# A change to a kernel

A Trainium2 kernel in Tile for eight cores. Each change is traced through the code before it is run; then its result is given, and at the end why.

## The reference

~~~python
import numpy as np
import jax
import jax.numpy as jnp
def _softmax(x, axis=-1):
    return jax.nn.softmax(x, axis=axis)
def _gelu(x):
    return jax.nn.gelu(x, approximate=True)
def _silu(x):
    return jax.nn.silu(x)
def _sigmoid(x):
    return jax.nn.sigmoid(x)
def _layernorm(x, axis=-1, eps=1e-05):
    m = jnp.mean(x, axis=axis, keepdims=True)
    v = jnp.var(x, axis=axis, keepdims=True)
    return (x - m) / jnp.sqrt(v + eps)
def _scatter_add(tgt, idx, src, axis=0):
    return tgt.at[idx].add(src)
def _segment_sum(src, seg, n):
    return jax.ops.segment_sum(src, seg, n)
kernel_name = 'mk_pixart_resid_d1_seqx_r8_b65e8d'
def setup_float32(seed: int=0):
    np.random.seed(seed)
    _w = jnp.asarray
    def _rec_inputs():
        import jax
        import jax.numpy as jnp
        _rk = jax.random.key(0)
        x = 7.22e-05 + 1 * jax.random.normal(jax.random.fold_in(_rk, 1), (4, 512, 128), jnp.float32)
        _lenS = 512 - jax.random.randint(jax.random.fold_in(_rk, 7), (4,), 0, max(1, 512 // 4) + 1, jnp.int32)
        _lenS2 = 77 - jax.random.randint(jax.random.fold_in(_rk, 8), (4,), 0, max(1, 77 // 4) + 1, jnp.int32)
        _ctx_1024P = jax.random.normal(jax.random.fold_in(_rk, 11), (4, 16, 128), jnp.float32)
        _ctx_1024c = jax.random.dirichlet(jax.random.fold_in(_rk, 511), 0.3 * jnp.ones((16,), jnp.float32), (4, 77))
        _ctx_1024t = jnp.einsum('bsk,bkd->bsd', _ctx_1024c, _ctx_1024P)
        _ctx_1024t = _ctx_1024t * jax.lax.rsqrt(jnp.mean(jnp.square(_ctx_1024t)) + 1e-12) * 0.953939
        ctx_1024 = 4.13588e-05 + 0.999923 * (_ctx_1024t + 0.3 * jax.random.normal(jax.random.fold_in(_rk, 611), (4, 77, 128), jnp.float32))
        condB_tau = jax.random.uniform(jax.random.fold_in(_rk, 12), (4,), jnp.float32, 0.0, 1.45372)
        fside_BxS2_0 = 0.0088954 + 1.00633 * jax.random.normal(jax.random.fold_in(_rk, 13), (4, 77), jnp.float32)
        return (x, ctx_1024, condB_tau, fside_BxS2_0)
    x, ctx_1024, condB_tau, fside_BxS2_0 = _rec_inputs()
    def _L0_xcond_setup():
        import jax, jax.numpy as jnp
        import numpy as np
        D_MODEL = 128
        N_HEADS = 16
        key = jax.random.key(0)
        ks = jax.random.split(key, 16)
        B, L, S, D = (4, 256, 256, D_MODEL)
        inp = {'q': jax.random.normal(ks[0], (B, L, D), jnp.float32), 'k': jax.random.normal(ks[1], (B, S, D), jnp.float32), 'v': jax.random.normal(ks[2], (B, S, D), jnp.float32), 'tau': jax.random.uniform(ks[3], (B, 1), jnp.float32, 0.5, 1.5), 'delta': jax.random.normal(ks[4], (B, S), jnp.float32)}
        s = 1.0 / np.sqrt(D)
        inp['Wq'] = jax.random.normal(ks[5], (D, D), jnp.float32) * s
        inp['bq'] = jnp.zeros((D,), jnp.float32)
        inp['Wk'] = jax.random.normal(ks[6], (D, D), jnp.float32) * s
        inp['bk'] = jnp.zeros((D,), jnp.float32)
        inp['Wv'] = jax.random.normal(ks[7], (D, D), jnp.float32) * s
        inp['bv'] = jnp.zeros((D,), jnp.float32)
        inp['Wo'] = jax.random.normal(ks[8], (D, D), jnp.float32) * s
        inp['bo'] = jnp.zeros((D,), jnp.float32)
        return inp
    _L0_xcond_all = _L0_xcond_setup()
    _L0_xcond_in = {k: v for k, v in _L0_xcond_all.items() if k in ('Wq', 'bq', 'Wk', 'bk', 'Wv', 'bv', 'Wo', 'bo')}
    del _L0_xcond_all
    def _L0_ffn_setup():
        import jax, jax.numpy as jnp
        import numpy as np
        N_HEADS = 4
        key = jax.random.key(0)
        k1, k2, k3, k4 = jax.random.split(key, 4)
        dmodel, n_experts, expert_size = (128, 64, 128)
        B, S = (4, 256)
        x = jax.random.normal(k1, (B, S, dmodel), dtype=jnp.float32)
        expert_sel = jax.random.normal(k2, (n_experts, dmodel), dtype=jnp.float32) * dmodel ** (-0.5)
        keys = jax.random.normal(k3, (n_experts, dmodel, expert_size), dtype=jnp.float32) * dmodel ** (-0.5)
        values = jax.random.normal(k4, (n_experts, expert_size, dmodel), dtype=jnp.float32) * (n_experts * expert_size) ** (-0.5)
        return {'x': x, 'expert_sel': expert_sel, 'keys': keys, 'values': values}
    _L0_ffn_all = _L0_ffn_setup()
    _L0_ffn_in = {k: v for k, v in _L0_ffn_all.items() if k in ('expert_sel', 'keys', 'values')}
    del _L0_ffn_all
    return {'x': x, 'ctx_1024': ctx_1024, 'condB_tau': condB_tau, 'fside_BxS2_0': fside_BxS2_0, 'L0_xcond_Wq': _L0_xcond_in['Wq'], 'L0_xcond_bq': _L0_xcond_in['bq'], 'L0_xcond_Wk': _L0_xcond_in['Wk'], 'L0_xcond_bk': _L0_xcond_in['bk'], 'L0_xcond_Wv': _L0_xcond_in['Wv'], 'L0_xcond_bv': _L0_xcond_in['bv'], 'L0_xcond_Wo': _L0_xcond_in['Wo'], 'L0_xcond_bo': _L0_xcond_in['bo'], 'L0_ffn_expert_sel': _L0_ffn_in['expert_sel'], 'L0_ffn_keys': _L0_ffn_in['keys'], 'L0_ffn_values': _L0_ffn_in['values']}
def reference_float32(x, ctx_1024, condB_tau, fside_BxS2_0, L0_xcond_Wq, L0_xcond_bq, L0_xcond_Wk, L0_xcond_bk, L0_xcond_Wv, L0_xcond_bv, L0_xcond_Wo, L0_xcond_bo, L0_ffn_expert_sel, L0_ffn_keys, L0_ffn_values):
    import jax
    import jax.numpy as jnp
    def _L0_xcond_ref(q, k, v, tau, delta, Wq, bq, Wk, bk, Wv, bv, Wo, bo):
        import jax, jax.numpy as jnp
        import numpy as np
        D_MODEL = 128
        N_HEADS = 16
        B, L, D = q.shape
        S = k.shape[1]
        H = N_HEADS
        E = D // H
        qh = (q @ Wq.T + bq).reshape(B, L, H, E)
        kh = (k @ Wk.T + bk).reshape(B, S, H, E)
        vh = (v @ Wv.T + bv).reshape(B, S, H, E)
        scale = 1.0 / np.sqrt(E).astype(np.float32)
        scores = jnp.einsum('blhe,bshe->bhls', qh, kh)
        scores = scores * tau[:, None, None, :] + delta[:, None, None, :]
        a = jax.nn.softmax(scale * scores, axis=-1)
        out = jnp.einsum('bhls,bshd->blhd', a, vh).reshape(B, L, D)
        return out @ Wo.T + bo
    def _L0_ffn_ref(x, expert_sel, keys, values):
        import jax, jax.numpy as jnp
        import numpy as np
        N_HEADS = 4
        B, S, d = x.shape
        n_experts = keys.shape[0]
        xf = x.reshape(-1, d)
        N = xf.shape[0]
        logits = xf @ expert_sel.T
        sel = jax.nn.sigmoid(logits)
        sel_val, sel_idx = jax.lax.top_k(sel, N_HEADS)
        gates = jnp.zeros((N, n_experts), dtype=x.dtype)
        gates = gates.at[jnp.arange(N)[:, None], sel_idx].set(sel_val)
        h = jnp.einsum('nd,kde->nke', xf, keys)
        scores = jax.nn.relu(h) * gates[:, :, None]
        out = jnp.einsum('nke,kev->nv', scores, values)
        return out.reshape(B, S, -1)
    x = x + _L0_xcond_ref(_layernorm(x, axis=-1), ctx_1024, ctx_1024, condB_tau[:, None], fside_BxS2_0, L0_xcond_Wq, L0_xcond_bq, L0_xcond_Wk, L0_xcond_bk, L0_xcond_Wv, L0_xcond_bv, L0_xcond_Wo, L0_xcond_bo)
    x = x + _L0_ffn_ref(_layernorm(x, axis=-1), L0_ffn_expert_sel, L0_ffn_keys, L0_ffn_values)
    return x
_drawn_inputs = setup_float32
def setup_float32(seed=0):
    import zlib
    import numpy as np
    out = dict(_drawn_inputs(seed))
    spreads = {'L0_xcond_bq': (0.0, 0.283),
     'L0_xcond_bk': (0.0, 0.8),
     'L0_xcond_bv': (0.0, 0.1),
     'L0_xcond_bo': (0.0, 0.1)}
    factors = {}
    for name, (base, spread) in spreads.items():
        noise = np.random.default_rng([zlib.crc32(name.encode()), seed]).standard_normal(out[name].shape)
        drawn = base * np.exp(spread * noise) if base else spread * noise
        out[name] = jnp.asarray(drawn.astype(out[name].dtype))
    for name, factor in factors.items():
        out[name] = (out[name] * factor).astype(out[name].dtype)
    return out
def setup_inputs():
    return {k: jnp.asarray(v).astype(jnp.bfloat16) for k, v in setup_float32(0).items()}
def reference(**inputs):
    out = reference_float32(**{k: v.astype(jnp.float32) for k, v in inputs.items()})
    return jax.tree.map(lambda v: v.astype(jnp.bfloat16), out)
~~~

## The kernel

This version passes the check below.

~~~python
import math
import re
from contextlib import ExitStack
import concourse.tile as tile
from concourse import mybir, bass
from concourse.libnrt import PhysicalAddress, get_dma_mask_from_physical, logical_to_physical_core_id
BF = mybir.dt.bfloat16
F32 = mybir.dt.float32
ACT = mybir.ActivationFunctionType
OP = mybir.AluOpType
AX = mybir.AxisListType
BATCH = ("core_a", "core_b")
CORES = ("core_a", "core_b", "hbm")
NQ = 16
H0 = [0, 1, 3, 4, 5]
CR = [128, 128, 128, 128, 104]
SC = 1.0 / math.sqrt(8.0)
NS, NH = 6, 4
ORDER = """
11G 37D 1S 0G 5S 38D 41D 149D 40D 3S 48A 39G 89D 43D 150A 17S 151A 21S 19S f19 63P0 f1 61P1 9G 153D 7S 64D 62A 13G f6
65P2 90A 44D 15S 91A 152D 68P3 92D 154P4 66D 29G 27S 155D 49G 35S 47G 23S f3 71P5 45A 42D 46G 94P1 74P0 95A 75A 72D 67D
156P2 69A 157D 52G 53G 81P4 98P1 158P0 162P0 50G 96P5 25S 159A 55G 85P2 70D 160P1 163D 161D 99A 97A 73A 168P2 166P3
102P0 86A 169D 167D 164P3 103D 31S 100P1 165A 51G 101D 76P2 170P1 77D 172P3 171A 79P0 78D 175P0 108P1 173A 80A 93G 178P3
83P5 106P2 176A 179A 104P2 105A 57G 109D 174P3 177P 107D 180P 110P1 112P1 181D 113A 111D 84D 182D 115P0 183P0 116A 184D
118P3 185P2 119A 33S 187A 114P1 117P 87P 88G 186A 120P 189P3 121D 192A 122D 190P5 193A 195A 196A 194D 277P2 278D 301P1
297P0 123P0 325P3 124D 197A 321P2 298A 198D 125P3 82D 131P 199D 127A 200P2 326A 305P0 129P1 132A 322A 293P3 302D 201D
126D 220P1 202S 130P0 306D 134D 191P 133A 294A 236P2 204G 221D 317P0 212P3 135A 329P1 138D 237A 136A 213A 318D 205G
256P2 59G 330D 273P0 137A 139D 248P3 309P1 257A 140P4 274A 249D 281P2 310A 285P0 286N 289P3 282A 290A 141D 244P1 275D
276P 228P2 142S 279D 280P 229A 232P3 283D 284P 287D 291D 288P 264P0 245A 303D 233A 295D 292P 299D 208P2 296P 268P1 265A
209N 216P3 206G 307D 260P0 269A 300P 144G 304P 224P1 311D 214D 217N 225A 210D 211P 145G 313P2 146G 218D 222D 215P 207G
319D 308P 314A 333P3 219P 147G 223P 261A 312P 234D 226D 240P1 315D 227P 238D 316P 320P 331D 252P2 323D 230D 324P 241A
253N 231P 148G 235P 327D 328P 239P 242D 246D 250D 334A 254D 243P 247P 266G 332P 251P 258D 262D 335D 255P 259P 263P 336P
270D 267P 271P 337D 272D
"""
def input_shard_spec():
    return {
        "x": (BATCH, "hbm", None),
        "ctx_1024": (BATCH, None, None),
        "condB_tau": (BATCH,),
        "fside_BxS2_0": (BATCH, None),
        "L0_ffn_keys": (CORES, None, None),
        "L0_ffn_values": (CORES, None, None),
    }
class Op:
    def __init__(self, name, eng, fn, deps, lat, take, free, part, bank):
        self.name, self.eng, self.fn, self.lat, self.take, self.free, self.part, self.bank = name, eng, fn, lat, take, free, part, bank
        self.deps = [d for d in deps if d is not None]
def kernel(tc, ins, outs):
    nc = tc.nc
    out = outs[0]
    V, A, P, PL = nc.vector, nc.scalar, nc.tensor, nc.gpsimd
    ops = []
    def add(name, eng, dur, fn, deps=(), lat=None, take=None, free=None, part=None, ps=None):
        if isinstance(eng, dict):
            g = fn
        else:
            eng = {eng: dur}
            g = (lambda on: fn()) if fn else None
        bank = [b for b in [free if any(e != "NONE" for e in eng) else None, *(ps if isinstance(ps, list) else [ps])] if b]
        op = Op(name, eng, g, deps, lat, take, free, part, bank)
        op.index = len(ops)
        ops.append(op)
        return op
    with tc.sbuf_pool(name="sb", bufs=1) as sb, tc.psum_pool(name="psum", bufs=1) as psum, ExitStack() as stack:
        T = {}
        SLOT = [0]
        hb = [psum.tile([128, 512], F32, name=f"hb{i}") for i in range(4)]
        sm = [psum.tile([128, 512], F32, name=f"sm{i}") for i in range(3)]
        acc = psum.tile([128, 512], F32, name="acc")
        def hbank(name):
            T[name] = hb[SLOT[0]]
            return T[name]
        def sbank(name, dt=F32):
            k = SLOT[0]
            p = sm[k % 3][:, (k // 3) * 256:(k // 3 + 1) * 256]
            T[name] = p if dt == F32 else p.bitcast(dt)
            return T[name]
        def row(ap):
            return ap.rearrange("(a b) -> a b", a=1)
        xs = sb.tile([128, 2, 128], BF, name="xs")
        ctx = sb.tile([77, 128], BF, name="ctx")
        wraw = {n: sb.tile([128, 128], BF, name="w" + n) for n in "qkvo"}
        sel = sb.tile([64, 128], BF, name="sel")
        bor = sb.tile([1, 256], BF, name="bor")
        boc = sb.tile([128, 1], BF, name="boc")
        colt = sb.tile([64, 1], F32, name="colt")
        colk = sb.tile([64, 2], F32, name="colk")
        colq = sb.tile([64, 2], F32, name="colq")
        colv = sb.tile([128, 1], F32, name="colv")
        colo = sb.tile([128, 1], F32, name="colo")
        KA = sb.tile([73, 1256], BF, name="KA")
        mk = [sb.tile([128, 4, 128], BF, name=f"mk{h}") for h in range(2)]
        mvl = [sb.tile([128, 4, 128], BF, name=f"mvl{h}") for h in range(2)]
        kch = [sb.tile([128, 8, 4, 128], BF, name=f"kc{h}") for h in range(2)]
        vch = [sb.tile([128, 8, 4, 128], BF, name=f"vc{h}") for h in range(2)]
        ident = sb.tile([128, 128], BF, name="ident")
        cmat = sb.tile([128, 128], BF, name="cmat")
        psel = sb.tile([64, 2, 2, 8, 4], BF, name="psel")
        eps = sb.tile([128, 1], F32, name="eps")
        ones = sb.tile([128, 128], BF, name="ones")
        warm = sb.tile([128, 256], BF, name="warm")
        mask8 = sb.tile([64, 8], BF, name="mask8")
        hm = sb.tile([128, 5, 3], BF, name="hm")
        ctxF = sb.tile([128, 640], BF, name="ctxF")
        mask = sb.tile([64, 8, 77], BF, name="mask")
        VA = sb.tile([128, 2, 5, 3, 9], BF, name="VA")
        QA = sb.tile([73, 2, 2, 128], BF, name="QA")
        NM = sb.tile([128, 2, 2, 73], BF, name="NM")
        gath = sb.tile([128, 2, 8, 128], BF, name="gath")
        mv = sb.tile([128, 2, 2], F32, name="mv")
        rstd = sb.tile([128, 2], F32, name="rstd")
        xc = [sb.tile([128, 128], BF, name=f"xc{j}") for j in range(2)]
        xn = [sb.tile([128, 128], BF, name=f"xn{j}") for j in range(2)]
        st = sb.tile([128, 2, 6], F32, name="st")
        ctxT = sb.tile([128, 77], BF, name="ctxT")
        wT = {n: sb.tile([128, 128], BF, name="wT" + n) for n in "qkvo"}
        woC = sb.tile([128, 128], BF, name="woC")
        selT = sb.tile([128, 128], BF, name="selT")
        xnT = [sb.tile([128, 128], BF, name=f"xnT{j}") for j in range(2)]
        kb = [sb.tile([64, 77], BF, name=f"kb{g}") for g in range(2)]
        xcT = [sb.tile([128, 128], BF, name=f"xcT{j}") for j in range(2)]
        grow = [sb.tile([1, 64 * 128], BF, name=f"grow{j}") for j in range(2)]
        R = [[sb.tile([128, 512], BF, name=f"R{j}_{q}") for q in range(NQ)] for j in range(2)]
        osb = [sb.tile([128, 128], BF, name=f"osb{j}") for j in range(2)]
        def evac(name, dst, src, deps, n=128, bias=None, **kw):
            def f(on):
                d, s_ = dst(), src()
                if on == "ACT":
                    A.copy(d, s_) if bias is None else A.activation(d, s_, ACT.Identity, bias=bias)
                elif bias is None:
                    V.tensor_copy(d, s_)
                else:
                    V.tensor_scalar(d, s_, bias, None, OP.add)
            ta, td = 0.052 + n / 1200, n / 960
            if bias is not None:
                ta, td = ta + 0.09, td + 0.06
            return add(name, {"ACT": ta, "DVE": td}, None, f, deps, **kw)
        def ld(name, dst, src, dur=0.01, eng="SP"):
            e = {"SP": nc.sync, "POOL": PL}[eng]
            o = add("i_" + name, eng, 0.38 if eng == "SP" else 0.5, lambda: e.dma_start(out=dst, in_=src), lat=1.0)
            return add("l_" + name, "DMAQ", dur, None, [o])
        def transp(name, src, deps, n=128, m=128):
            def f():
                p = sbank(name, BF)
                P.transpose(p[0:m, 0:n], src, ident[0:n, 0:n])
            return add(name, "PE", 0.066, f, deps + [c_id], take="s")
        def f():
            PL.memset(eps[:], 1e-5)
            PL.memset(ident[:], 0.0)
            PL.affine_select(out=ident[:], in_=ident[:], compare_op=OP.not_equal, fill=1.0, base=0, pattern=[[-1, 128]],
                             channel_multiplier=1)
        c_id = add("c_id", "POOL", 0.75, f)
        l_x = ld("x", xs[:], ins["x"][0].rearrange("(p j) d -> p j d", j=2), 0.182)
        l_ctx = ld("ctx", ctx[:], ins["ctx_1024"][0], 0.11)
        l_wk = ld("wk", wraw["k"][:], ins["L0_xcond_Wk"][:], 0.182)
        l_wq = ld("wq", wraw["q"][:], ins["L0_xcond_Wq"][:], 0.182)
        l_bk = ld("bk", colk[:], ins["L0_xcond_bk"][:].rearrange("(g p) -> p g", g=2), eng="POOL")
        l_tau = ld("tau", colt[:], ins["condB_tau"][:].partition_broadcast(64), eng="POOL")
        l_bq = ld("bq", colq[:], ins["L0_xcond_bq"][:].rearrange("(g p) -> p g", g=2), eng="POOL")
        l_dl = ld("dl", KA[72:73, 0:1232].rearrange("a (h s) -> a h s", s=77),
                  ins["fside_BxS2_0"][:].unsqueeze(1).to_broadcast([1, 16, 77]))
        def ldw(name, dst, src, h):
            return ld(name, dst[:], ins[src][h * 4:h * 4 + 4].rearrange("k d e -> d k e"), 0.728)
        l_mk = [ldw("mk0", mk[0], "L0_ffn_keys", 0)]
        l_wv = ld("wv", wraw["v"][:], ins["L0_xcond_Wv"][:], 0.182)
        l_wo = ld("wo", wraw["o"][:], ins["L0_xcond_Wo"][:], 0.182)
        l_mk.append(ldw("mk1", mk[1], "L0_ffn_keys", 1))
        l_mv = [ldw("mv0", mvl[0], "L0_ffn_values", 0)]
        l_sel = ld("sel", sel[:], ins["L0_ffn_expert_sel"][:], 0.1)
        l_bv = ld("bv", colv[:], ins["L0_xcond_bv"][:].rearrange("(p a) -> p a", a=1), eng="POOL")
        l_boc = ld("boc", boc[:], ins["L0_xcond_bo"][:].rearrange("(p a) -> p a", a=1))
        l_bor = ld("bor", bor[:].rearrange("a (r d) -> a r d", r=2), row(ins["L0_xcond_bo"][:]).unsqueeze(1).to_broadcast([1, 2, 128]))
        l_mv.append(ldw("mv1", mvl[1], "L0_ffn_values", 1))
        add("c_warm", "DVE", 0.3, lambda: V.memset(warm[:], 0.5))
        c_gath = add("c_gath", "DVE", 1.3, lambda: V.memset(gath[:], 0.0))
        c_ones = add("c_ones", "POOL", 0.14, lambda: PL.memset(ones[:], 1.0))
        def f():
            with nc.allow_low_precision("a sum of zeros and one one"):
                V.tensor_reduce(mask8[:], ident[0:64, 0:64].rearrange("p (h i) -> p h i", i=8), AX.X, OP.add)
        c_m8 = add("c_m8", "DVE", 0.15, f, [c_id])
        c_qa = add("c_qa", "DVE", 0.35, lambda: V.tensor_copy(
            QA[64:73, :, :, :].rearrange("r j g t -> r (j g t)"), ident[64:73, 72:73].to_broadcast([9, 512])), [c_id])
        c_cm = add("c_cm", "DVE", 0.12, lambda: V.tensor_scalar(cmat[:], ident[:], -1.0 / 128, None, OP.add), [c_id])
        c_pad = add("c_pad", "DVE", 0.06, lambda: V.memset(KA[:, 1232:1256], 0.0))
        c_cp = add("c_cp", "DVE", 0.06, lambda: V.memset(ctxF[:, 616:640], 0.0))
        c_mask = add("c_mask", "ACT", 0.7, lambda: A.activation(
            mask[:], mask8[:].unsqueeze(2).to_broadcast([64, 8, 77]), ACT.Identity, scale=colt[:]), [c_m8, l_tau])
        def f():
            cm = tc.collective(replica_groups=[list(range(8))],
                               shared_outs=[kch[0][:], kch[1][:], vch[0][:], vch[1][:], gath[:]], sems=6)
            T["cc"] = stack.enter_context(cm)
        w_in = add("w_in", "POOL", 1.0, f, [c_gath], lat=0.0)
        c_hot = []
        for g in range(2):
            def f(on, g=g):
                e = {"POOL": PL.tensor_copy, "DVE": V.tensor_copy, "ACT": A.copy}[on]
                e(KA[64:72, g * 616:(g + 1) * 616].rearrange("r (h s) -> r h s", s=77),
                  ident[64:72, 64:72].unsqueeze(2).to_broadcast([8, 8, 77]))
            c_hot.append(add(f"c_hot{g}", {"POOL": 0.68, "DVE": 0.42, "ACT": 0.65}, None, f, [c_id]))
        def f():
            PL.memset(NM[:], 0.0)
            PL.memset(NM[:, :, :, 72:73], 1.0)
        c_nm = add("c_nm", "POOL", 0.45, f)
        def f():
            PL.memset(hm[:], 1.0)
            for c in range(5):
                o_ = 128 * c - 77 * H0[c]
                PL.affine_select(out=hm[:, c, :], in_=hm[:, c, :], pattern=[[-77, 3]], compare_op=OP.is_ge, fill=0.0,
                                 base=o_, channel_multiplier=1)
                PL.affine_select(out=hm[:, c, :], in_=hm[:, c, :], pattern=[[77, 3]], compare_op=OP.is_ge, fill=0.0,
                                 base=76 - o_, channel_multiplier=-1)
        c_hm = add("c_hm", "POOL", 2.0, f)
        def f():
            for g in range(2):
                PL.tensor_copy(VA[:, g, :, :, 8:9], hm[:].unsqueeze(3))
        c_va = add("c_va", "POOL", 0.35, f, [c_hm])
        def f():
            perm = ident[0:64, 0:64].rearrange("k (r h i) -> k h r i", r=8, h=2)
            PL.tensor_copy(psel[:, 0, :, :, :], perm)
            PL.tensor_scalar(psel[:, 1, :, :, :], perm, -1.0, None, OP.mult)
        c_ps = add("c_ps", "POOL", 0.35, f, [c_id])
        def bc(i, dst, src):
            cc = T["cc"]
            n = cc.remote_dma_broadcast_einops(dst[:], src[:], remote_sem=cc.sems[i], repeat="R p k f -> S p R k f")
            cc.wait_inc(cc.sems[i], n, acquire=[dst[:]])
        w_rdy = []
        for i, (dst_, src_, l) in enumerate([(kch[0], mk[0], l_mk[0]), (kch[1], mk[1], l_mk[1]), (vch[0], mvl[0], l_mv[0]),
                                             (vch[1], mvl[1], l_mv[1])]):
            o = add(f"i_w{i}", "POOL", 0.06, lambda i=i, dst_=dst_, src_=src_: bc(i, dst_, src_), [l, w_in, l_bv], lat=0.37)
            w_rdy.append(add(f"w{i}", "DMAQ", 2.913, None, [o], lat=0.9))
        w_k, w_v = w_rdy[0:2], w_rdy[2:4]
        o = transp("tctx", ctx[:], [l_ctx], n=77)
        o_ctxT = evac("ctxT", lambda: ctxT[:], lambda: T["tctx"][:, 0:77], [o], n=77, free=o)
        o = transp("twk", wraw["k"][:], [l_wk])
        o_wkT = evac("wkT", lambda: wT["k"][:], lambda: T["twk"][:, 0:128], [o], free=o)
        o_ka = []
        for g in range(2):
            def f(g=g):
                p = sbank(f"kT{g}")
                P.matmul(p[0:64, 0:77], wT["k"][:, g * 64:(g + 1) * 64], ctxT[:], start=True, stop=True)
            o = add(f"kT{g}", "PE", 0.09, f, [o_wkT, o_ctxT], take="s")
            o = evac(f"kb{g}", lambda g=g: kb[g][:], lambda g=g: T[f"kT{g}"][0:64, 0:77], [o, l_bk], n=77, bias=colk[:, g:g + 1], free=o)
            o_ka.append(add(f"KA{g}", "DVE", 0.39, lambda g=g: V.tensor_tensor(
                KA[0:64, g * 616:(g + 1) * 616].rearrange("r (h s) -> r h s", s=77), kb[g][:].unsqueeze(1).to_broadcast([64, 8, 77]),
                mask[:], OP.mult), [o, c_mask]))
        o = transp("twq", wraw["q"][:], [l_wq])
        o_wq = evac("wqT", lambda: wT["q"][:], lambda: T["twq"][:, 0:128], [o], free=o)
        def f(on):
            (A.copy if on == "ACT" else V.tensor_copy)(
                ctxF[:, 0:616].rearrange("d (h s) -> d h s", s=77), ctxT[:].unsqueeze(1).to_broadcast([128, 8, 77]))
        o_ctxF = add("ctxF", {"ACT": 0.62, "DVE": 0.42}, None, f, [o_ctxT, c_cp])
        o = transp("twv", wraw["v"][:], [l_wv])
        o = evac("wvT", lambda: wT["v"][:], lambda: T["twv"][:, 0:128], [o], free=o)
        def f():
            p = hbank("vp")
            for g in range(2):
                for c in range(5):
                    P.matmul(p[:, (g * 5 + c) * 24:(g * 5 + c + 1) * 24], ctxF[:, c * 128:(c + 1) * 128],
                             wT["v"][:, g * 64 + H0[c] * 8:g * 64 + H0[c] * 8 + 24], start=True, stop=True)
        o_vp = add("vp", "PE", 0.26, f, [o, o_ctxF], take="h")
        o_va = []
        for g in range(2):
            o_va.append(add(f"VA{g}", "DVE", 0.22, lambda g=g: V.tensor_tensor(
                VA[:, g, :, :, 0:8], T["vp"][:, g * 120:(g + 1) * 120].rearrange("p (c i e) -> p c i e", c=5, i=3),
                hm[:].unsqueeze(3).to_broadcast([128, 5, 3, 8]), OP.mult), [o_vp, c_hm, c_va] + o_va, free=o_vp if g else None, ps=o_vp))
        def f():
            p = sbank("tw")
            P.matmul(p[:, 0:128], wraw["o"][:], cmat[:], start=True, stop=True)
        o = add("twoC", "PE", 0.07, f, [l_wo, c_cm], take="s")
        o_woC = evac("woC", lambda: woC[:], lambda: T["tw"][:, 0:128], [o], free=o)
        o = transp("two", wraw["o"][:], [l_wo])
        o_wo = evac("woT", lambda: wT["o"][:], lambda: T["two"][:, 0:128], [o], free=o)
        def f():
            p = sbank("tbo")
            P.matmul(p[:, 0:1], cmat[:], boc[:], start=True, stop=True)
        o = add("tbo", "PE", 0.07, f, [l_boc, c_cm], take="s")
        o_colo = evac("colo", lambda: colo[:], lambda: T["tbo"][:, 0:1], [o], n=1, free=o)
        def f():
            p = sbank("tsel")
            P.matmul(p[:, 0:128], sel[:], psel[:].rearrange("k a h r i -> k (a h r i)"), start=True, stop=True)
        o = add("tsel", "PE", 0.12, f, [l_sel, c_ps], take="s")
        o_sel = evac("selT", lambda: selT[:], lambda: T["tsel"][:, 0:128], [o], free=o)
        o_acc = add("acc0", "PE", 0.2, lambda: P.matmul(acc[:, 0:256], ones[0:1, :], bor[:], start=True, stop=False, skip_group_check=True),
                    [l_bor, c_ones], ps="acc")
        libt = sb.tile([128, 128], BF, name="libt")
        c_lib = add("lib", "POOL", 4.2, lambda: PL.partition_broadcast(libt[:], ones[0:1, :], channels=128), [c_ones])
        o_xcT, o_G, G = [], [[], []], [[], []]
        o_av_free = None
        for j in range(2):
            def f(j=j):
                V.bn_stats(st[:, j, :], xs[:, j, :])
                V.bn_aggr(mv[:, j, :], st[:, j, :])
            o = add(f"stats{j}", "DVE", 0.4, f, [l_x], lat=0.17)
            o_st = o
            o = add(f"ln{j}", "ACT", 0.19, lambda j=j: A.activation(rstd[:, j:j + 1], mv[:, j, 1:2], ACT.Ln, bias=eps[:]), [o, c_id], lat=0.14)
            o = add(f"rstd{j}", "ACT", 0.1, lambda j=j: A.activation(rstd[:, j:j + 1], rstd[:, j:j + 1], ACT.Exp, scale=-0.5), [o], lat=0.15)
            o = add(f"xn{j}", "DVE", 0.225, lambda j=j: V.tensor_scalar(
                xn[j][:], xs[:, j, :], mv[:, j, 0:1], rstd[:, j:j + 1], OP.subtract, OP.mult), [o])
            o_xc = add(f"xc{j}", {"DVE": 0.165, "POOL": 0.57}, None, lambda on, j=j: {"DVE": V, "POOL": PL}[on].tensor_scalar(
                xc[j][:], xs[:, j, :], mv[:, j, 0:1], None, OP.subtract), [o_st])
            o = transp(f"tx{j}", xn[j][:], [o])
            o_xnT = evac(f"xnT{j}", lambda j=j: xnT[j][:], lambda j=j: T[f"tx{j}"][:, 0:128], [o], free=o)
            o_q, o_nm = [], []
            for g in range(2):
                def f(j=j, g=g):
                    p = sbank(f"qp{j}{g}")
                    P.matmul(p[0:64, 0:128], wT["q"][:, g * 64:(g + 1) * 64], xnT[j][:], start=True, stop=True)
                o = add(f"q{j}{g}", "PE", 0.11, f, [o_xnT, o_wq], take="s")
                o_q.append(evac(f"QA{j}{g}", lambda j=j, g=g: QA[0:64, j, g, :], lambda j=j, g=g: T[f"qp{j}{g}"][0:64, 0:128],
                                [o, l_bq], bias=colq[:, g:g + 1], free=o))
            for g in range(2):
                o_red = []
                for b in range(2):
                    def f(j=j, b=b, g=g):
                        s1 = hbank(f"s1_{j}{g}{b}")
                        P.matmul(s1[:, 0:308], QA[:, j, g, :], KA[:, g * 616 + b * 308:g * 616 + (b + 1) * 308], start=True, stop=True)
                    o = add(f"s1_{j}{g}{b}", "PE", 0.158, f, [o_q[g], o_ka[g], l_dl, c_hot[g], c_qa], take="h")
                    def f(j=j, b=b, g=g):
                        V.tensor_reduce(NM[:, j, g, 64 + b * 4:68 + b * 4], T[f"s1_{j}{g}{b}"][:, 0:308].rearrange("t (h s) -> t h s", s=77),
                                        AX.X, OP.max, negate=True)
                    o_red.append(add(f"red{j}{g}{b}", "DVE", 0.385, f, [o, c_nm], free=o))
                o = transp(f"nmT{j}{g}", NM[:, j, g, :], o_red, m=73)
                o_nm.append(evac(f"nm{j}{g}", lambda j=j, g=g: QA[64:73, j, g, :], lambda j=j, g=g: T[f"nmT{j}{g}"][64:73, 0:128], [o], free=o))
            PT = sb.tile([128, 10, 128], BF, name=f"PT{j}")
            o_av = []
            for b, (c0, c1) in enumerate([(0, 4), (4, 8), (8, 10)]):
                def f(j=j, b=b, c0=c0, c1=c1):
                    s2 = hbank(f"s2_{j}{b}")
                    for c in range(c0, c1):
                        k0 = (c // 5) * 616 + (c % 5) * 128
                        P.matmul(s2[:, (c - c0) * 128:(c - c0 + 1) * 128], KA[:, k0:k0 + 128], QA[:, j, c // 5, :], start=True, stop=True)
                n = (c1 - c0) * 128
                o = add(f"s2_{j}{b}", "PE", 0.067 * (c1 - c0), f, [o_nm[c0 // 5], o_nm[(c1 - 1) // 5], c_pad] + o_ka, take="h")
                o = add(f"exp{j}{b}", "ACT", 0.052 + n / 1200, lambda j=j, b=b, PT=PT, c0=c0, c1=c1, n=n: A.activation(
                    PT[:, c0:c1, :].rearrange("s h t -> s (h t)"), T[f"s2_{j}{b}"][:, 0:n], ACT.Exp, scale=SC), [o], free=o)
                def f(j=j, b=b, PT=PT, c0=c0, c1=c1):
                    if b == 0:
                        sbank(f"av{j}")
                    for c in range(c0, c1):
                        h0 = (c // 5) * 8 + H0[c % 5]
                        P.matmul(T[f"av{j}"][:, h0 * 9:(h0 + 3) * 9], PT[0:CR[c % 5], c, :],
                                 VA[0:CR[c % 5], c // 5, c % 5, :, :].rearrange("p i e -> p (i e)"),
                                 start=(c == 0), stop=(c == 9), skip_group_check=True)
                o_av.append(add(f"av{j}{b}", "PE", 0.026 * (c1 - c0), f, [o] + o_va + o_av, take="s" if b == 0 else None, ps=o_av[0] if b else None,
                                lat=0.05 if b < 2 else None))
            rc = sb.tile([128, 16], F32, name=f"rc{j}")
            at = sb.tile([128, 16, 8], BF, name=f"at{j}")
            def avv(j=j):
                return T[f"av{j}"][:, 0:144].rearrange("t (h e) -> t h e", e=9)
            o = add(f"rc{j}", "DVE", 0.17, lambda rc=rc, avv=avv: V.reciprocal(rc[:], avv()[:, :, 8]), o_av, ps=o_av[0])
            o = add(f"at{j}", "DVE", 0.205, lambda rc=rc, at=at, avv=avv: V.tensor_tensor(
                at[:], avv()[:, :, 0:8], rc[:].unsqueeze(2).to_broadcast([128, 16, 8]), OP.mult), [o], free=o_av[0])
            def f(j=j, at=at):
                p = sbank(f"tat{j}", BF)
                P.transpose(p[:, 0:128], at[:].rearrange("t h e -> t (h e)"), ident[:])
            o = add(f"tat{j}", "PE", 0.07, f, [o, c_id], take="s")
            aT = sb.tile([128, 128], BF, name=f"aT{j}")
            o_aT = evac(f"aT{j}", lambda aT=aT: aT[:], lambda j=j: T[f"tat{j}"][:, 0:128], [o, l_bv], bias=colv[:], free=o)
            def f(j=j, aT=aT):
                p = sbank(f"x2p{j}")
                P.matmul(p[:, 0:128], xc[j][:], ident[:], start=True, stop=False)
                P.matmul(p[:, 0:128], woC[:], aT[:], start=False, stop=True)
            o_x2 = add(f"x2p{j}", "PE", 0.14, f, [o_aT, o_woC, o_xc], take="s")
            o = evac(f"xcT{j}", lambda j=j: xcT[j][:], lambda j=j: T[f"x2p{j}"][:, 0:128], [o_x2, o_colo], bias=colo[:], ps=o_x2)
            o_xcT.append(o)
            sq = sb.tile([128, 128], BF, name=f"sq{j}")
            o_sq = add(f"sq{j}", "ACT", 0.25, lambda j=j, sq=sq: A.activation(sq[:], T[f"x2p{j}"][:, 0:128], ACT.Square, bias=colo[:]),
                       [o_x2], ps=o_x2)
            add(f"x2f{j}", "NONE", 0.0, None, [o, o_sq], lat=0.0, free=o_x2)
            def f(j=j, sq=sq):
                p = sbank(f"sp{j}")
                P.matmul(p[:, 0:1], sq[:], ones[:, 0:1], start=True, stop=True)
            o_sp = add(f"sp{j}", "PE", 0.03, f, [o_sq, c_ones], take="s")
            def f(j=j):
                lp = sbank(f"lp{j}")
                P.matmul(lp[:, 0:128], xcT[j][:], selT[:], start=True, stop=True)
            o_lp = add(f"lp{j}", "PE", 0.07, f, [o_xcT[j], o_sel], take="s")
            def f(j=j, aT=aT):
                P.matmul(acc[:, j * 128:(j + 1) * 128], aT[:], wT["o"][:], start=False, stop=False, skip_group_check=True)
                P.matmul(acc[:, j * 128:(j + 1) * 128], ident[:], xs[:, j, :], start=False, stop=False, skip_group_check=True)
            o_acc = add(f"acc{j + 1}", "PE", 0.14, f, [o_aT, o_wo, o_acc], ps="acc")
            lnv = sb.tile([128, 1], F32, name=f"lnv{j}")
            hln = sb.tile([128, 1], F32, name=f"hln{j}")
            r2 = sb.tile([128, 1], F32, name=f"r2{j}")
            E = sb.tile([128, 64], F32, name=f"E{j}")
            m8 = sb.tile([128, 8], F32, name=f"m8{j}")
            gt = sb.tile([128, 64], BF, name=f"gt{j}")
            gT = sb.tile([64, 128], BF, name=f"gT{j}")
            o = add(f"lnv{j}", "ACT", 0.15, lambda j=j, lnv=lnv: A.activation(lnv[:], T[f"sp{j}"][:, 0:1], ACT.Ln, bias=eps[:], scale=1.0 / 128),
                    [o_sp], free=o_sp, lat=0.15)
            o1 = add(f"r2{j}", "ACT", 0.1, lambda lnv=lnv, r2=r2: A.activation(r2[:], lnv[:], ACT.Exp, scale=-0.5), [o], lat=0.15)
            o2 = add(f"hln{j}", "DVE", 0.07, lambda lnv=lnv, hln=hln: V.tensor_scalar(hln[:], lnv[:], -0.5, None, OP.mult), [o])
            o3 = add(f"E{j}", "ACT", 0.2, lambda j=j, E=E, r2=r2: A.activation(E[:], T[f"lp{j}"][:, 64:128], ACT.Exp, scale=r2[:]),
                     [o1, o_lp], lat=0.15, ps=o_lp)
            o3 = add(f"L{j}", "ACT", 0.15, lambda E=E: A.activation(E[:], E[:], ACT.Ln, bias=1.0), [o3], lat=0.15)
            o3 = add(f"S{j}", "ACT", 0.24, lambda E=E, hln=hln: A.activation(E[:], E[:], ACT.Exp, bias=hln[:], scale=-1.0), [o3, o2])
            om = add(f"m8{j}", "DVE", 0.135, lambda j=j, m8=m8: V.max(m8[:], T[f"lp{j}"][:, 0:64]), [o_lp], ps=o_lp)
            o = add(f"gt{j}", "DVE", 0.2, lambda j=j, gt=gt, m8=m8, E=E: V.scalar_tensor_tensor(
                gt[:], T[f"lp{j}"][:, 0:64], m8[:, 3:4], E[:], OP.is_ge, OP.mult), [o3, om], free=o_lp)
            o = transp(f"tg{j}", gt[:], [o], m=64)
            o = evac(f"gT{j}", lambda gT=gT: gT[:], lambda j=j: T[f"tg{j}"][0:64, 0:128], [o], free=o)
            o = ld(f"grow{j}", grow[j][:].rearrange("a (k t) -> a k t", t=128), gT[:], 0.1)
            ops[-2].deps.append(ops[-3])
            for c, n in enumerate([8, 8, 16, 16, 16] if j == 0 else [16, 16, 16, 16]):
                e0 = len(G[j]) * 4
                t_ = sb.tile([128, n, 128], BF, name=f"G{j}_{c}")
                og = add(f"G{j}{c}", "POOL", 0.374 + n * 0.0625, lambda j=j, e0=e0, n=n, t_=t_: PL.partition_broadcast(
                    t_[:].rearrange("p k t -> p (k t)"), grow[j][:, e0 * 128:(e0 + n) * 128], channels=128), [o, c_lib])
                for i in range(n // 4):
                    o_G[j].append(og)
                    G[j].append(t_[:, i * 4:(i + 1) * 4, :].rearrange("p k t -> p (k t)"))
        PEQ = 0.264
        o_fin = []
        for j in range(2):
            o_last = None
            for q in range(NQ):
                def f(j=j, q=q):
                    h = hbank(f"h{j}_{q}")
                    for i in range(4):
                        P.matmul(h[:, i * 128:(i + 1) * 128], kch[q // 8][:, q % 8, i, :], xcT[j][:], start=True, stop=True)
                o_h = add(f"h{j}_{q}", "PE", PEQ, f, [o_xcT[j], w_k[q // 8]], take="h")
                def f(on, j=j, q=q):
                    if on == "ACT":
                        A.activation(R[j][q][:], T[f"h{j}_{q}"][:], ACT.Relu)
                    elif on == "DVE":
                        V.tensor_scalar(R[j][q][:], T[f"h{j}_{q}"][:], 0.0, None, OP.max)
                    else:
                        T[f"fused{j}_{q}"] = True
                o = add(f"r{j}_{q}", {"ACT": 0.478, "DVE": 0.6, "NONE": 0.0}, None, f, [o_h], free=o_h)
                def f(on, j=j, q=q):
                    if T.get(f"fused{j}_{q}"):
                        V.scalar_tensor_tensor(R[j][q][:], T[f"h{j}_{q}"][:], 0.0, G[j][q], OP.max, OP.mult)
                    else:
                        {"DVE": V, "POOL": PL}[on].tensor_tensor(R[j][q][:], R[j][q][:], G[j][q], OP.mult)
                o = add(f"m{j}_{q}", {"DVE": 0.335, "POOL": 1.11}, None, f, [o, o_G[j][q]], part=o)
                def f(j=j, q=q):
                    for i in range(4):
                        P.matmul(acc[:, j * 128:(j + 1) * 128], R[j][q][:, i * 128:(i + 1) * 128], vch[q // 8][:, q % 8, i, :],
                                 start=False, stop=(q == NQ - 1 and i == 3), skip_group_check=True)
                o_last = add(f"y{j}_{q}", "PE", PEQ, f, [o, w_v[q // 8], o_acc, o_last], lat=0.0 if q < NQ - 1 else None, ps="acc")
            o_fin.append(evac(f"osb{j}", lambda j=j: osb[j][:], lambda j=j: acc[:, j * 128:(j + 1) * 128], [o_last], ps="acc"))
        def dummy(n):
            while n:
                k = min(n, 2)
                P.matmul(acc[:, 256:256 + k * 128], warm[:, 0:128], warm[:, 0:k * 128], start=True, stop=True, skip_group_check=True)
                n -= k
        ENG = {"P": "PE", "A": "ACT", "D": "DVE", "G": "POOL", "S": "SP", "N": "NONE"}
        with tc.manual_schedule():
            A.preload_act_table_set("natural_log_exp_and_others")
            for tok in ORDER.split():
                if tok[0] == "f":
                    dummy(int(tok[1:]))
                else:
                    i, e, k = re.match(r"(\d+)([A-Z])(\d*)", tok).groups()
                    SLOT[0] = int(k or 0)
                    ops[int(i)].fn(ENG[e])
        cc = T["cc"]
        ov = out[:].flatten().rearrange("(r p j d) -> p j r d", r=8, p=128, j=2)
        done = sorted(range(2), key=lambda j: [re.split("[A-Z]", t)[0] for t in ORDER.split()].index(str(o_fin[j].index)))
        for j in done:
            recv = cc.sems[4 + j]
            for arm in tc.SwitchCoreId([mybir.EngineType.Pool], n=512):
                rank = arm.logical % 8
                base = arm.logical - rank
                pd = logical_to_physical_core_id(base, arm.node_id_4, trn_type="TRN2")
                pa = PhysicalAddress.from_phys(pd)
                msk = get_dma_mask_from_physical(arm.pa.phys, pd)
                cc.remote_dma(gath[:, j, rank], osb[j][:], remote_sem=recv, pid=pa.pnc, routing_id=pa.rid, dma_engine_mask=msk)
                if rank == 0:
                    tot = 0
                    for r in range(8):
                        pr = logical_to_physical_core_id(base + r, arm.node_id_4, trn_type="TRN2")
                        tot += get_dma_mask_from_physical(pr, pd).bit_count()
                    cc.wait_inc(recv, tot, acquire=[gath[:, j]])
        for j in done:
            nc.sync.dma_start(out=ov[:, j], in_=gath[:, j])
        stack.close()
~~~

## The check

Each version is built for the chip and then run in the instruction-level simulator with its race detector on. The run must end, and the outputs must be finite and agree with the reference within bounds. A version can fail by a data race, a semaphore race, a deadlock, NaN or inf, wrong values, a read of memory that it has not written, or a refusal by the build. The simulator fills memory that was never written with NaN and refuses most reads of bytes that still belong to an earlier tile. Tile gives a tile its slot at its first write; tiles of one tag take their slots in the order in which the code first writes them, while other ready work may be reordered; a deadlock over slots is found when the kernel is built.

## Change 1, to the kernel above

~~~diff
--- before.py
+++ after.py
@@ -17,20 +17,20 @@
 SC = 1.0 / math.sqrt(8.0)
 NS, NH = 6, 4
 ORDER = """
-11G 37D 1S 0G 5S 38D 41D 149D 40D 3S 48A 39G 89D 43D 150A 17S 151A 21S 19S f19 63P0 f1 61P1 9G 153D 7S 64D 62A 13G f6
-65P2 90A 44D 15S 91A 152D 68P3 92D 154P4 66D 29G 27S 155D 49G 35S 47G 23S f3 71P5 45A 42D 46G 94P1 74P0 95A 75A 72D 67D
-156P2 69A 157D 52G 53G 81P4 98P1 158P0 162P0 50G 96P5 25S 159A 55G 85P2 70D 160P1 163D 161D 99A 97A 73A 168P2 166P3
-102P0 86A 169D 167D 164P3 103D 31S 100P1 165A 51G 101D 76P2 170P1 77D 172P3 171A 79P0 78D 175P0 108P1 173A 80A 93G 178P3
-83P5 106P2 176A 179A 104P2 105A 57G 109D 174P3 177P 107D 180P 110P1 112P1 181D 113A 111D 84D 182D 115P0 183P0 116A 184D
-118P3 185P2 119A 33S 187A 114P1 117P 87P 88G 186A 120P 189P3 121D 192A 122D 190P5 193A 195A 196A 194D 277P2 278D 301P1
-297P0 123P0 325P3 124D 197A 321P2 298A 198D 125P3 82D 131P 199D 127A 200P2 326A 305P0 129P1 132A 322A 293P3 302D 201D
-126D 220P1 202S 130P0 306D 134D 191P 133A 294A 236P2 204G 221D 317P0 212P3 135A 329P1 138D 237A 136A 213A 318D 205G
-256P2 59G 330D 273P0 137A 139D 248P3 309P1 257A 140P4 274A 249D 281P2 310A 285P0 286N 289P3 282A 290A 141D 244P1 275D
-276P 228P2 142S 279D 280P 229A 232P3 283D 284P 287D 291D 288P 264P0 245A 303D 233A 295D 292P 299D 208P2 296P 268P1 265A
-209N 216P3 206G 307D 260P0 269A 300P 144G 304P 224P1 311D 214D 217N 225A 210D 211P 145G 313P2 146G 218D 222D 215P 207G
-319D 308P 314A 333P3 219P 147G 223P 261A 312P 234D 226D 240P1 315D 227P 238D 316P 320P 331D 252P2 323D 230D 324P 241A
-253N 231P 148G 235P 327D 328P 239P 242D 246D 250D 334A 254D 243P 247P 266G 332P 251P 258D 262D 335D 255P 259P 263P 336P
-270D 267P 271P 337D 272D
+37D 1S 43D 0G 3S 44D 38D 5S 7S 41D 19S 9G 11G 15S f18 61P0 40D 149D 89D 62D f3 63P1 48A 21S 31S 13G 47A 23S 150A 151A
+90A 42D 46G f2 71P2 64D 27S 152D 72D 25S 91A f1 65P3 92D 154P4 68P0 155D 74P5 45A 94P2 69D 95D 70D f1 158P1 52G 66A 93G
+159A 49G 33S f1 156P2 67D f1 166P0 83P4 157A 79P0 167D 75A 81P3 29G 17S 96P1 160P1 73A 82A 162P2 97A 84A 168P3 161D f1
+76P0 98P2 99A 50G 51G 85P3 80A 163D f1 164P1 169D 165D 100P1 102P2 101D 170P5 171A 172P3 173A 103D f1 175P1 77D 86D
+104P4 106P2 78D f1 178P3 f1 108P0 53G 174P2 176A 107D 179A 55G 177P 105D f1 180P 109D 181D 112P1 110P0 57G 39G 182D f3
+183P1 184D 111A 115P2 113A 87P 118P3 153G 185P5 116A 187A 114P3 f4 189P4 186D 117P 119A f1 120P 121D 192A 193A 190P2
+273P0 194D 122D 277P1 278D 195A 281P2 285P3 123P0 274A 196A 124D f1 289P0 198D 197A f1 125P1 282A 126A 293P1 199D 200P3
+286D f1 208P2 127A 129P4 212P3 201D 131P 202S 290D 130P0 209D 294A 132A 297P1 35S 216P0 191P 213A 133A 135A 220P3 224P2
+134D 298A 217D f1 301P0 88G 136A 225A 228P1 138D 204G 221D 137A 302D f1 232P2 229A 305P3 139D 306D 236P0 233A 140P2 205G
+237A 309P1 310A 141D 313P2 275D 317P3 279D 283D 240P0 314A 276P 244P1 287D 280P 245A 142S 291D 295D 284P 241A 321P2 299D
+59G 318N 206G 144G 288P 248P1 303D 322A 307D 292P 311D 249A 325P0 210D 296P 326A 252P2 300P 214D 329P1 145G 315D 146G
+253A 333P0 304P 256P2 218D 330A 211P 260P1 215P 308P 319D 257A 334A 207G 312P 222D 219P 226D 230D 223P 264P2 227P 261A
+234D 231P 316P 238D 268P3 320P 235P 323D 324P 327D 265A 331D 335D 147G 328P 239P 242D 332P 148G 246D 243P 250D 254D 336P
+269A 247P 251P 258D 255P 262D 259P 266D 263P 270D 267P 271P 272D 337D
 """
 def input_shard_spec():
     return {
@@ -223,10 +223,10 @@
             cc = T["cc"]
             n = cc.remote_dma_broadcast_einops(dst[:], src[:], remote_sem=cc.sems[i], repeat="R p k f -> S p R k f")
             cc.wait_inc(cc.sems[i], n, acquire=[dst[:]])
-        w_rdy = []
+        w_rdy, o = [], None
         for i, (dst_, src_, l) in enumerate([(kch[0], mk[0], l_mk[0]), (kch[1], mk[1], l_mk[1]), (vch[0], mvl[0], l_mv[0]),
                                              (vch[1], mvl[1], l_mv[1])]):
-            o = add(f"i_w{i}", "POOL", 0.06, lambda i=i, dst_=dst_, src_=src_: bc(i, dst_, src_), [l, w_in, l_bv], lat=0.37)
+            o = add(f"i_w{i}", "POOL", 0.06, lambda i=i, dst_=dst_, src_=src_: bc(i, dst_, src_), [l, w_in, l_bv, o], lat=0.37)
             w_rdy.append(add(f"w{i}", "DMAQ", 2.913, None, [o], lat=0.9))
         w_k, w_v = w_rdy[0:2], w_rdy[2:4]
         o = transp("tctx", ctx[:], [l_ctx], n=77)
@@ -405,20 +405,20 @@
                 e0 = len(G[j]) * 4
                 t_ = sb.tile([128, n, 128], BF, name=f"G{j}_{c}")
                 og = add(f"G{j}{c}", "POOL", 0.374 + n * 0.0625, lambda j=j, e0=e0, n=n, t_=t_: PL.partition_broadcast(
-                    t_[:].rearrange("p k t -> p (k t)"), grow[j][:, e0 * 128:(e0 + n) * 128], channels=128), [o, c_lib])
+                    t_[:].rearrange("p k t -> p (k t)"), grow[j][:, e0 * 128:(e0 + n) * 128], channels=128), [o, c_lib] + o_G[j][-1:])
                 for i in range(n // 4):
                     o_G[j].append(og)
                     G[j].append(t_[:, i * 4:(i + 1) * 4, :].rearrange("p k t -> p (k t)"))
         PEQ = 0.264
         o_fin = []
         for j in range(2):
-            o_last = None
+            o_last = o_m = o_h = None
             for q in range(NQ):
                 def f(j=j, q=q):
                     h = hbank(f"h{j}_{q}")
                     for i in range(4):
                         P.matmul(h[:, i * 128:(i + 1) * 128], kch[q // 8][:, q % 8, i, :], xcT[j][:], start=True, stop=True)
-                o_h = add(f"h{j}_{q}", "PE", PEQ, f, [o_xcT[j], w_k[q // 8]], take="h")
+                o_h = add(f"h{j}_{q}", "PE", PEQ, f, [o_xcT[j], w_k[q // 8], o_h], take="h")
                 def f(on, j=j, q=q):
                     if on == "ACT":
                         A.activation(R[j][q][:], T[f"h{j}_{q}"][:], ACT.Relu)
@@ -427,12 +427,13 @@
                     else:
                         T[f"fused{j}_{q}"] = True
                 o = add(f"r{j}_{q}", {"ACT": 0.478, "DVE": 0.6, "NONE": 0.0}, None, f, [o_h], free=o_h)
-                def f(on, j=j, q=q):
+                def f(j=j, q=q):
                     if T.get(f"fused{j}_{q}"):
                         V.scalar_tensor_tensor(R[j][q][:], T[f"h{j}_{q}"][:], 0.0, G[j][q], OP.max, OP.mult)
                     else:
-                        {"DVE": V, "POOL": PL}[on].tensor_tensor(R[j][q][:], R[j][q][:], G[j][q], OP.mult)
-                o = add(f"m{j}_{q}", {"DVE": 0.335, "POOL": 1.11}, None, f, [o, o_G[j][q]], part=o)
+                        V.tensor_tensor(R[j][q][:], R[j][q][:], G[j][q], OP.mult)
+                o = add(f"m{j}_{q}", "DVE", 0.335, f, [o, o_G[j][q], o_m], lat=0.16, part=o)
+                o_m = o
                 def f(j=j, q=q):
                     for i in range(4):
                         P.matmul(acc[:, j * 128:(j + 1) * 128], R[j][q][:, i * 128:(i + 1) * 128], vch[q // 8][:, q % 8, i, :],
~~~

### Trace

1. The diff, hunk by hunk.
   - `ORDER` is replaced. It changes the issue order of all ops, the slots given to `hb[0..3]` and `sm[k % 3]`, and the places of the `f<n>` tokens, which write `acc[:, 256:...]`.
   - `w_rdy, o = [], None` adds the previous `o` to the deps of `i_w{i}`.
   - `G{j}{c}` gains `o_G[j][-1:]` as a dep.
   - `o_last = o_m = o_h = None`, and `h{j}_{q}` gains the dep `o_h`.
   - `m{j}_{q}` becomes DVE only, with `def f(j=j, q=q)`, a dep on `o_m` and a `lat`.

2. Do the dep edits change any instruction? `deps` is stored in `Op` and read nowhere in the emission loop, which only calls `ops[int(i)].fn(ENG[e])`. `None` deps are filtered out. For `m`, `eng` is now a string, so `g = (lambda on: fn())` and `f()` takes no engine; the signature matches. No `add` is added or removed, so the indices hold: `c_id` 0, `acc0` 87, `stats1` 149, `acc1` 131, `acc2` 191, h/r/m/y of j=0 from 208, `osb0` 272, j=1 from 273, `osb1` 337. These edits are inert. What matters is `ORDER`.

3. Does a read come before its write at the start of the new order? `37D` writes `warm` before `f18`. `0G` writes `ident` and `eps` before `41D`, `61P0` and `150A`. `1S` precedes `149D` and `89D`. `38D` (gath) precedes `46G`. `11G` and `40D` precede `45A`; `9G` precedes `69D`; `13G` precedes `159A`. `66A` and `45A` precede `67D`. `166P0` (s1_110) follows `159A`, `70D`, `48A`, `15S` and `41D`, so all 73 rows of QA and KA are written. `49G` precedes `167D`. All of these have their writers ahead.

4. Middle of the order, `sm` slots. Slot 1 goes twk (read `64D`), q11 at `158P1` (read `159A`), q00 at `96P1` (read `97A`), nmT10 at `164P1` (read `165D`), then tat1 at `183P1`. Slot 2 goes twq (read `72D`), tx0 (`95D`), q10 (`157A`), q01 (`99A`), av1 at `174P2`, then lp1 at `190P2` after `182D`. Slot 4 goes tx1, tbo (read `84A`), nmT00 (`105D`), then sp1. No slot is retaken before its last reader is issued.

5. `hb` banks. hb0 holds s1_110 (read `167D`), vp (read `77D` and `78D`), s1_011 at `108P0` (read `109D`), then h1_0 at `273P0`. hb3 holds s1_111 (`169D`), s2_10 (`173A`), s2_12 (`179A`), s2_02 (`119A`), then h1_3 at `285P3`. The one fused pair is `318N`, whose `319D` still reads hb3 from `317P3`; the next taker of hb3 is `268P3`, after `319D`. These hold.

6. Can another `start=True` fall inside an open av group in the same bank? av1 runs `174P2`, `177P`, `180P` in sm2; the only other PE work between is `f1`, which targets `acc`. av0 runs `114P3`, `117P`, `120P` in sm0; between them come `f4`, `189P4` (sm1) and `f1`. Neither group is disturbed. `x2p` issues both its matmuls in one op. That suspicion closes for the `sm` banks.

7. The same question for `acc`. `acc` is `[128, 512]` F32, 2 KiB per partition, exactly one bank. `acc0` (`87P`) writes `acc[:, 0:256]` with `start=True, stop=False`. `acc1`, `acc2` and every `y` write with `start=False`, relying on set bits to add. `dummy` issues `P.matmul(acc[:, 256:256 + k * 128], ..., start=True, stop=True, skip_group_check=True)`: same bank, 128 output partitions, so all four quadrants. The Trainium skill (PSUM page) states that a matmul with `first_mm` clears the written bits over the whole 2 KiB bank on the quadrants written, leaving data alone, and that a later one without it overwrites where the bit is clear. In the old order the tokens were `f19 f1 f6 f3`, all before `87P`. Where are they now?

8. New order after `87P`: `114P3 f4 189P4`, `119A f1 120P`, `124D f1 289P0`, `197A f1 125P1`, `286D f1 208P2`, then `131P`, then `191P`, then `217D f1 301P0`, and only later the first `y` ops, `276P` (y1_0) and `211P` (y0_0).

9. Run the bits by hand. After `87P`, columns 0..255 have bits set and hold bo. `f4` (two dummies of 256 columns) clears the bank and sets only 256..511. At `131P`, the first matmul finds columns 0..127 clear and overwrites, so bo is lost there; the second adds x. `191P` does the same to 128..255. The data is then x plus attention without bo. `f1` before `301P0` clears bits 0..255 again. `276P`, matmul i=0, writes columns 128..255 without start, finds the bits clear and overwrites x plus attention with one FFN term; i=1..3 and later `y` ops add. `211P` does the same for columns 0..127. `osb0` and `osb1` thus carry only the FFN sum, without the residual of unit-scale x.

10. Does bank-wide clearing apply in the simulator, or only to the written columns? The passing code answers: av0 used slot 1 (`114P1`), which earlier held q01 (`98P1`), a plain matmul setting bits on columns 0..127. av0 starts only at c=0 on 27 columns; c=1..4 would add to stale data unless the start cleared the whole bank. That code passes, so the clear is wider than the output.

11. Could something fail earlier by another class? All writers of `acc` are on PE, whose matmuls complete in program order by the TensorEngine page, so no race arises there. The data is finite (`warm` is 0.5). The broadcasts follow their loads: `17S` before `53G`, `23S` before `55G`, `25S` before `57G`, `35S` before `59G`; `59G` precedes `308P` and `243P`, the first users of `vch[1]`. `88G` and `39G` write their tiles before use. No new operand or space appears.

12. Weighing: the one fault found is certain on every schedule, since PE order is fixed by the listing. The run should end with finite outputs that miss x, attention and bo. The forecast is wrong values.

Verdict before the run: it gives wrong values (chance of passing: 3 in 100).

### Result

The version gave wrong values.

~~~text
AssertionError: relative error 9.907495e-01 > 2e-2
assert 0.9907495327660228 < 0.02
~~~

## Trying a fix

Steps 7 to 9 found this fault. The relative error of 9.907495e-01, against 2e-2, fits an `osb` holding only the FFN sum. The repair must leave the `acc` written bits set after `acc0`; making later dummies accumulate does that and keeps the new `ORDER` whole.

~~~diff
--- before.py
+++ after.py
@@ -444,5 +444,6 @@
             while n:
                 k = min(n, 2)
-                P.matmul(acc[:, 256:256 + k * 128], warm[:, 0:128], warm[:, 0:k * 128], start=True, stop=True, skip_group_check=True)
+                P.matmul(acc[:, 256:256 + k * 128], warm[:, 0:128], warm[:, 0:k * 128], start=not T.get("seeded"), stop=True,
+                         skip_group_check=True)
                 n -= k
         ENG = {"P": "PE", "A": "ACT", "D": "DVE", "G": "POOL", "S": "SP", "N": "NONE"}
@@ -456,4 +457,6 @@
                     SLOT[0] = int(k or 0)
                     ops[int(i)].fn(ENG[e])
+                    if ops[int(i)].name == "acc0":
+                        T["seeded"] = True
         cc = T["cc"]
         ov = out[:].flatten().rearrange("(r p j d) -> p j r d", r=8, p=128, j=2)
~~~

After `87P` no dummy clears the bank, so bo, attention and x survive until the `y` sums. `acc0` leaves the bits of columns 256 to 511 clear, so `f4` overwrites and later dummies add finite values that nobody reads. Their columns stay apart from 0 to 255. The added risk is small: `stop=True` without a start, which the last `y` already uses. A second fault hidden in the reordered list weighs more. Chance of passing: 90 in 100.

The patched version passed the check.

The run confirms that the later dummies' bank-wide clears were the only fault the check saw; the patched version was not run on a chip. The patch cures it: the dummies of all seven tokens after `87P` stay in place, clear nothing and write only columns 256 up, which nothing reads. It adds no order and gives up no part of the change. The dependency edits were not run without the new `ORDER`.

## Why change 1 failed

The Trainium skill (PSUM page) gives the rule: a matmul with `start=True` clears the written bits of the whole bank on its quadrants, and a later matmul without it overwrites wherever the bit is clear. The old order had `f19 f1 f6 f3`, all before `87P`, which protected `acc` from the same `dummy`. By the skill page a chip would silently give the same wrong numbers.

The trace in hindsight. Steps 7 to 9 decided it. Step 8 lists six dummy tokens after `87P` and misses a seventh, the `f1` before `232P2`; it too comes after `191P` and before the first `y`, so the outcome is the same. Step 10 is unsound: "That code passes, so the clear is wider than the output" leans on q01 (`98P1`), but `170P1` (nmT11) and `110P1` (nmT01) transpose into the same slot before `114P1`, and the skill page says such transposes clear the bank's bits. The doubt it meant to close, whether the simulator clears the whole bank, is settled by the failing and the patched version, which differ only in the start flag of the dummies after `87P`.

To carry over. When a reorder moves matmuls that use `start=True`, warm-ups included, check whether any now falls between the start and the last add of an accumulation in the same PSUM bank and quadrants, even at disjoint columns.
